# A change to a kernel

A Trainium2 kernel in Tile for eight cores. Each change is traced through the code before it is run; then its result is given, and at the end why.

## The inputs

From the reference program:

~~~python
kernel_name = 'mk_flamingo_gated_d1_seqx_r4_aeed24'
~~~

The reference program's inputs, by name, type and shape, before any split over the cores:

~~~text
x: bfloat16 [16, 256, 256]
ctx_1024: bfloat16 [16, 256, 256]
g_xattn: bfloat16 [1]
g_ffn: bfloat16 [1]
L0_xattn_w_q: bfloat16 [256, 256]
L0_xattn_b_q: bfloat16 [256]
L0_xattn_w_k: bfloat16 [256, 256]
L0_xattn_b_k: bfloat16 [256]
L0_xattn_w_v: bfloat16 [256, 256]
L0_xattn_b_v: bfloat16 [256]
L0_xattn_w_o: bfloat16 [256, 256]
L0_xattn_b_o: bfloat16 [256]
L0_ffn_conf_w: bfloat16 [8, 256]
L0_ffn_conf_b: bfloat16 [8]
L0_ffn_gate_w: bfloat16 [8, 1024, 256]
L0_ffn_up_w: bfloat16 [8, 1024, 256]
L0_ffn_down_w: bfloat16 [8, 256, 1024]
L0_ffn_wealth: bfloat16 [8]
~~~

## The kernel

This version passes the check below. Parts that the changes do not touch are left out, as marked.

~~~python
import concourse.bass as bass
import concourse.tile as tile
from concourse import dve_ops, mybir
BF = mybir.dt.bfloat16
F16 = mybir.dt.float16
F32 = mybir.dt.float32
I32 = mybir.dt.int32
U32 = mybir.dt.uint32
ALU = mybir.AluOpType
ACTF = mybir.ActivationFunctionType
AX = mybir.AxisListType
PSUM = bass.MemoryType.PSUM
ENGS = [mybir.EngineType.PE, mybir.EngineType.Activation, mybir.EngineType.DVE]
GROUPS = [list(range(8))]
ALL8 = ("core_a", "core_b", "hbm")
def input_shard_spec():
    return {
        "x": (ALL8, None, None),
        "ctx_1024": (ALL8, None, None),
        "L0_ffn_gate_w": (None, ALL8, None),
        "L0_ffn_up_w": (None, ALL8, None),
        "L0_ffn_down_w": (None, None, ALL8),
    }
def kernel(tc, ins, outs):
    nc = tc.nc
    from contextlib import ExitStack
    with ExitStack() as es:
        sb = es.enter_context(tc.tile_pool(name="sb", bufs=1))
        es.enter_context(tc.manual_schedule(engines=set(ENGS) | {mybir.EngineType.Pool}))
        es1 = es.enter_context(ExitStack())
        p1 = es1.enter_context(tc.tile_pool(name="p1", bufs=1))
        wk = es1.enter_context(tc.tile_pool(name="wk", bufs=2))
        def row(ap):
            return ap.rearrange("(o n) -> o n", o=1)
        x_sb = sb.tile([128, 4, 256], BF, name="x_sb")
        ctx_sb = p1.tile([128, 4, 256], BF, name="ctx_sb")
        wnat = {n: p1.tile([128, 2, 256], BF, name=f"wnat_{n}") for n in "qkvo"}
        gate_sb = p1.tile([128, 8, 256], BF, name="gate_sb")
        up_sb = p1.tile([128, 8, 256], BF, name="up_sb")
        down_sb = p1.tile([128, 8, 2, 128], BF, name="down_sb")
        def load_w(eng, n):
            eng.dma_start(out=wnat[n][:], in_=ins[f"L0_xattn_w_{n}"][:].rearrange("(o p) d -> p o d", p=128))
# ... lines 43 to 46 left out
        misc = sb.tile([1, 32], BF, name="misc")
        nc.vector.memset(misc[:], 0.0)
        conf_sb = sb.tile([8, 256], BF, name="conf_sb")
        brow = {}
        for n in ("q", "k"):
            brow[n] = sb.tile([1, 16, 32], BF, name=f"brow_{n}")
# ... lines 53 to 56 left out
        table = sb.tile([1, 2], F32, name="table")
# ... lines 58 to 65 left out
        bocol = sb.tile([128, 2], BF, name="bocol")
        nc.sync.dma_start(out=bocol[:], in_=ins["L0_xattn_b_o"][:].rearrange("(c p) -> p c", p=128))
        brow["o"] = sb.tile([1, 1, 256], BF, name="brow_o")
        nc.sync.dma_start(out=brow["o"][:, 0, :], in_=row(ins["L0_xattn_b_o"][:]))
        ball = p1.tile([128, 1, 256], BF, name="ball")
        nc.sync.dma_start(out=ball[:, 0, :], in_=row(ins["L0_xattn_b_v"][:]).to_broadcast([128, 256]))
        load_w(nc.sync, "o")
        nc.scalar.dma_start(out=gate_sb[:], in_=ins["L0_ffn_gate_w"][:].rearrange("e p d -> p e d"))
        nc.sync.dma_start(out=up_sb[:], in_=ins["L0_ffn_up_w"][:].rearrange("e p d -> p e d"))
        nc.sync.dma_start(out=down_sb[:], in_=ins["L0_ffn_down_w"][:].rearrange("e (o p) i -> p e o i", p=128))
        identf = sb.tile([128, 128], F32, name="identf")
        ident = sb.tile([128, 128], BF, name="ident")
        nc.gpsimd.memset(identf[:], 0.0)
        nc.gpsimd.affine_select(out=identf[:], in_=identf[:], compare_op=ALU.not_equal, fill=1.0, base=0, pattern=[[-1, 128]], channel_multiplier=1)
        ones = sb.tile([1, 128], BF, name="ones")
        nc.vector.memset(ones[:], 1.0)
        onesf = sb.tile([1, 128], F32, name="onesf")
        nc.vector.memset(onesf[:], 1.0)
        mhalf = sb.tile([128, 2], F32, name="mhalf")
        nc.vector.memset(mhalf[:], -0.5)
        wT = {}
        for n in ("q", "k"):
            wT[n] = p1.tile([128, 2, 16, 32], BF, name=f"wT_{n}")
            nc.vector.memset(wT[n][:], 0.0)
        va, mpad = [], []
        for b in range(2):
            va.append(p1.tile([128, 2, 16, 17], BF, name=f"va{b}"))
            nc.gpsimd.memset(va[b][:, :, :, 16:17], 1.0)
            mpad.append(p1.tile([128, 2, 16, 32], BF, name=f"mpad{b}"))
            nc.vector.memset(mpad[b][:], 0.0)
        nc.vector.tensor_copy(out=ident[:], in_=identf[:])
        iota8 = sb.tile([128, 2, 2, 8], F32, name="iota8")
        nc.gpsimd.iota(iota8[:], pattern=[[0, 2], [0, 2], [1, 8]], base=0, channel_multiplier=0, allow_small_or_imprecise_dtypes=True)
        pre = sb.tile([128, 4, 16], F32, name="pre")
        nc.gpsimd.memset(pre[:], 0.0)
        slots = sb.tile([128, 1024], F16, name="slots")
        nc.gpsimd.iota(slots[:], pattern=[[1, 1024]], base=1, channel_multiplier=0, allow_small_or_imprecise_dtypes=True)
        onesb = sb.tile([128, 128], BF, name="onesb")
        nc.gpsimd.memset(onesb[:], 1.0)
        tri = sb.tile([128, 128], BF, name="tri")
        nc.gpsimd.affine_select(out=tri[:], in_=onesb[:], compare_op=ALU.is_gt, fill=0.0, base=0, pattern=[[1, 128]], channel_multiplier=-1)
        all_w = [sb.tile([128, 8, 1536], BF, name=f"all_w{k}") for k in range(4)]
        with tc.tile_pool(name="ps1", bufs=1, space=PSUM) as ps:
            def pE(shape=(128, 512), dt=F32):
                return ps.tile(list(shape), dt, name="pE", tag="E", bufs=3)
            def pM():
                return ps.tile([128, 2, 256], F32, name="pM", tag="M", bufs=3)
            def pX(shape, dt=F32):
                return ps.tile(list(shape), dt, name="pX", tag="X", bufs=1)
            def ln_stats(src):
                st = wk.tile([128, 2, 6], F32, name="ln_st", tag="ln_st")
                mv = wk.tile([128, 2, 2], F32, name="ln_mv", tag="ln_mv")
                rs = wk.tile([128, 2], F32, name="ln_rs", tag="ln_rs")
                for i in range(2):
                    nc.vector.bn_stats(out=st[:, i, :], in_=src[:, i, :])
                for i in range(2):
                    nc.vector.bn_aggr(out=mv[:, i, :], in_=st[:, i, :])
                nc.vector.tensor_scalar(rs[:], mv[:, :, 1], 1e-5, None, ALU.add)
                nc.gpsimd.tensor_tensor(out=rs[:], in0=rs[:], in1=mhalf[:], op=ALU.pow)
                return mv, rs
            def turn_tokens(dst, src, b):
                pt = pE((128, 2, 256), BF)
                for qt in range(2):
                    for ib in range(2):
                        nc.tensor.transpose(pt[:, ib, qt * 128:(qt + 1) * 128], src[:, 2 * b + qt, ib * 128:(ib + 1) * 128], ident[:])
                nc.scalar.copy(out=dst[:, :, b * 256:(b + 1) * 256], in_=pt[:])
            def turn_w(n, pt):
                for ib in range(2):
                    for ob in range(2):
                        nc.tensor.transpose(pt[:, ib, ob * 128:(ob + 1) * 128], wnat[n][:, ob, ib * 128:(ib + 1) * 128], ident[:])
                if n in ("q", "k"):
                    nc.vector.tensor_copy(out=wT[n][:, :, :, 0:16], in_=pt[:].rearrange("p i (h d) -> p i h d", d=16))
                else:
                    wT[n] = p1.tile([128, 2, 256], BF, name=f"wT_{n}")
                    nc.scalar.copy(out=wT[n][:], in_=pt[:])
            xn = p1.tile([128, 4, 256], BF, name="xn")
            xT = p1.tile([128, 2, 512], BF, name="xT")
            xnT = p1.tile([128, 2, 512], BF, name="xnT")
            ctxT = p1.tile([128, 2, 512], BF, name="ctxT")
            qp = p1.tile([128, 4, 512], BF, name="qp")
            kp = p1.tile([128, 4, 512], BF, name="kp")
# ... lines 147 to 151 left out
            for b in range(2):
                mv, rs = stats[b]
                for i in range(2):
                    nc.vector.tensor_scalar(xn[:, 2 * b + i, :], x_sb[:, 2 * b + i, :], mv[:, i, 0:1], rs[:, i:i + 1], ALU.subtract, ALU.mult)
            turn_w("k", pE((128, 2, 256), BF))
            turn_w("q", pE((128, 2, 256), BF))
            pcol = pX((128, 8))
            for i, n in enumerate(("q", "k")):
                for g in range(4):
                    nc.tensor.matmul(pcol[:, i * 4 + g:i * 4 + g + 1], lhsT=brow[n][:, g * 4:(g + 1) * 4, :].rearrange("p h d -> p (h d)"), rhs=ones[:, 0:1], start=True, stop=True)
            bcol = sb.tile([128, 8], F32, name="bcol")
            nc.vector.tensor_scalar(bcol[:, 0:4], pcol[:, 0:4], 0.25, None, ALU.mult)
            nc.vector.tensor_copy(out=bcol[:, 4:8], in_=pcol[:, 4:8])
            for b in range(2):
                turn_tokens(xnT, xn, b)
            def proj(n, g, src):
                pe = pE()
                for ib in range(2):
                    nc.tensor.matmul(pe[:], lhsT=wT[n][:, ib, g * 4:(g + 1) * 4, :].rearrange("p h d -> p (h d)"), rhs=src[:, ib, :], start=(ib == 0), stop=(ib == 1))
                if n == "q":
                    nc.scalar.activation(out=qp[:, g, :], in_=pe[:], func=ACTF.Identity, bias=bcol[:, g:g + 1], scale=0.25)
                else:
                    nc.vector.tensor_scalar(kp[:, g, :], pe[:], bcol[:, 4 + g:5 + g], None, ALU.add)
            def proj_v(b):
                pv = pE((128, 2, 256))
                for kt in range(2):
                    for ib in range(2):
                        nc.tensor.matmul(pv[:, kt, :], lhsT=ctxT[:, ib, b * 256 + kt * 128:b * 256 + (kt + 1) * 128], rhs=wT["v"][:, ib, :], start=(ib == 0), stop=(ib == 1))
                nc.vector.tensor_tensor(out=va[b][:, :, :, 0:16], in0=pv[:].rearrange("p t (h d) -> p t h d", d=16),
                                        in1=ball[:].to_broadcast([128, 2, 256]).rearrange("p t (h d) -> p t h d", d=16), op=ALU.add)
            my_w = [p1.tile([128, 1536], BF, name=f"my_w{k}") for k in range(4)]
            def turn_expert(e, copy):
                pt = pE((128, 768), BF)
                for ib in range(2):
                    nc.tensor.transpose(pt[:, ib * 128:(ib + 1) * 128], gate_sb[:, e, ib * 128:(ib + 1) * 128], ident[:])
                for ib in range(2):
                    nc.tensor.transpose(pt[:, 256 + ib * 128:256 + (ib + 1) * 128], up_sb[:, e, ib * 128:(ib + 1) * 128], ident[:])
                for ib in range(2):
                    nc.tensor.transpose(pt[:, 512 + ib * 128:512 + (ib + 1) * 128], down_sb[:, e, ib, :], ident[:])
                copy(out=my_w[e // 2][:, (e % 2) * 768:(e % 2 + 1) * 768], in_=pt[:])
            mpads, pms, qas, pxs, pas, atts = {}, {}, {}, {}, {}, {}
            def at(i):
                return i // 4, i % 4, slice((i // 4) * 256, (i // 4 + 1) * 256)
            def scores(i, jp):
                b, g, bq = at(i)
                for j in (2 * jp, 2 * jp + 1):
                    pms[i, j] = pM()
                for qt in range(2):
                    for j in (2 * jp, 2 * jp + 1):
                        r = slice(32 * j, 32 * j + 32)
                        nc.tensor.matmul(pms[i, j][:, qt, :], lhsT=qp[r, g, b * 256 + qt * 128:b * 256 + (qt + 1) * 128], rhs=kp[r, g, bq], start=True, stop=True)
            def rowmax(i, j):
                b, g, bq = at(i)
                nc.vector.tensor_reduce(out=mpad[b][:, :, g * 4 + j, 16:17].rearrange("p t o -> p (t o)"), in_=pms.pop((i, j))[:], axis=AX.X, op=ALU.max, negate=True)
            def turn_max(i):
                b, g, bq = at(i)
                mt = pX((128, 256), BF)
                for qt in range(2):
                    nc.tensor.transpose(mt[:, qt * 128:(qt + 1) * 128], mpad[b][:, qt, g * 4:(g + 1) * 4, :].rearrange("p h d -> p (h d)"), ident[:])
                qas[i] = mt
            def shift_q(i):
                b, g, bq = at(i)
                mt = qas[i]
                qas[i] = wk.tile([128, 256], BF, name="qa", tag="qa")
                nc.vector.tensor_tensor(out=qas[i][:], in0=mt[:], in1=qp[:, g, bq], op=ALU.add)
            def exps(i, jp):
                b, g, bq = at(i)
                pes = {j: pE((128, 2, 256)) for j in (2 * jp, 2 * jp + 1)}
                for kb in range(2):
                    for j in pes:
                        r = slice(32 * j, 32 * j + 32)
                        nc.tensor.matmul(pes[j][:, kb, :], lhsT=kp[r, g, b * 256 + kb * 128:b * 256 + (kb + 1) * 128], rhs=qas[i][r, :], start=True, stop=True)
                for j in pes:
                    pxs[i, j] = wk.tile([128, 2, 256], BF, name="pexp", tag="pexp", bufs=8)
                    nc.scalar.activation(out=pxs[i, j][:], in_=pes[j][:], func=ACTF.Exp)
            def weighted(i):
                b, g, bq = at(i)
                if g % 2 == 0:
                    pas[i // 2] = ps.tile([128, 2, 2, 4, 17], F32, name="pa", tag="P", bufs=1)
                pa = pas[i // 2]
                for j in range(4):
                    px = pxs.pop((i, j))
                    for qt in range(2):
                        for kb in range(2):
                            nc.tensor.matmul(pa[:, g % 2, qt, j, :], lhsT=px[:, kb, qt * 128:(qt + 1) * 128], rhs=va[b][:, kb, g * 4 + j, :], start=(kb == 0), stop=(kb == 1))
            def normalise(i):
                b, g, bq = at(i)
                pa = pas[i // 2]
                if g == 1:
                    atts[b] = p1.tile([128, 2, 256], BF, name=f"att{b}")
                rc = wk.tile([128, 2, 2, 4, 1], F32, name="rc", tag="rc")
                nc.vector.reciprocal(out=rc[:], in_=pa[:, :, :, :, 16:17])
                for qt in range(2):
                    nc.vector.tensor_tensor(
                        out=atts[b][:, qt, (g - 1) * 64:(g + 1) * 64].rearrange("p (a h d) -> p a h d", a=2, d=16),
                        in0=pa[:, :, qt, :, 0:16], in1=rc[:, :, qt].to_broadcast([128, 2, 4, 16]), op=ALU.mult)
            cst = {}
            def split3(src, n):
                parts = sb.tile([128, 3, 2, 8], BF, name=f"{n}_parts")
                rest = sb.tile([128, 2, 8], F32, name=f"{n}_rest")
                nc.gpsimd.tensor_copy(out=parts[:, 0], in_=src)
                nc.gpsimd.tensor_tensor(out=rest[:], in0=src, in1=parts[:, 0], op=ALU.subtract)
                nc.gpsimd.tensor_copy(out=parts[:, 1], in_=rest[:])
                nc.gpsimd.tensor_tensor(out=parts[:, 2], in0=rest[:], in1=parts[:, 1], op=ALU.subtract)
                return parts
            def prep0():
                miscf = sb.tile([1, 32], F32, name="miscf")
                nc.scalar.copy(out=miscf[:], in_=misc[:])
                conf_f = sb.tile([8, 256], F32, name="conf_f")
                nm = sb.tile([8, 1], F32, name="nm")
                nc.scalar.activation(out=conf_f[:], in_=conf_sb[:], func=ACTF.Copy, accum_out=nm[:])
                nc.gpsimd.tensor_scalar(nm[:], nm[:], 1.0 / 256.0, None, ALU.mult)
                nc.gpsimd.tensor_scalar(conf_f[:], conf_f[:], nm[:], None, ALU.subtract)
                cst.update(miscf=miscf, conf_f=conf_f)
            def prep1():
                pm = pX((128, 32))
                nc.tensor.matmul(pm[:], lhsT=onesf[:], rhs=cst["miscf"][:], start=True, stop=True)
                tg = sb.tile([128, 2], F32, name="tg")
                nc.scalar.activation(out=tg[:], in_=pm[:, 0:2], func=ACTF.Tanh)
                cbw = sb.tile([128, 2, 8], F32, name="cbw")
                nc.scalar.copy(out=cbw[:, 0, :], in_=pm[:, 8:16])
                nc.scalar.activation(out=cbw[:, 1, :], in_=pm[:, 16:24], func=ACTF.Copy, scale=0.5)
                cst.update(tg=tg, cbw=cbw)
            def prep2():
                pc = pX((128, 2, 8))
                for ib in range(2):
                    nc.tensor.transpose(pc[:, ib, :], cst["conf_f"][:, ib * 128:(ib + 1) * 128], identf[0:8, 0:8])
                confT = sb.tile([128, 2, 8], F32, name="confT")
                nc.scalar.copy(out=confT[:], in_=pc[:])
                cst.update(confp=split3(confT[:], "conf"))
            def prep3():
                pw = pX((128, 7, 8))
                for db in range(2):
                    for i, (ob, n) in enumerate((ob, n) for ob in range(2) for n in range(3)):
                        nc.tensor.matmul(pw[:, db, :], lhsT=wnat["o"][:, ob, db * 128:(db + 1) * 128], rhs=cst["confp"][:, n, ob, :], start=(i == 0), stop=(i == 5))
                for t in range(4):
                    for i, (ib, n) in enumerate((ib, n) for ib in range(2) for n in range(3)):
                        nc.tensor.matmul(pw[:, 2 + t, :], lhsT=xT[:, ib, t * 128:(t + 1) * 128], rhs=cst["confp"][:, n, ib, :], start=(i == 0), stop=(i == 5))
                for i, (ib, n) in enumerate((ib, n) for ib in range(2) for n in range(3)):
                    nc.tensor.matmul(pw[:, 6, :], lhsT=bocol[:, ib:ib + 1].to_broadcast([128, 128]), rhs=cst["confp"][:, n, ib, :], start=(i == 0), stop=(i == 5))
                lx = sb.tile([128, 7, 8], F32, name="lx")
                nc.scalar.copy(out=lx[:], in_=pw[:])
                lb = sb.tile([128, 1, 8], F32, name="lb")
                nc.scalar.activation(out=lb[:, 0, :], in_=pw[:, 6, :], func=ACTF.Copy, scale=cst["tg"][:, 0:1])
                cst.update(wcp=split3(lx[:, 0:2, :], "wc"))
                nc.gpsimd.tensor_tensor(out=lx[:, 2:6, :], in0=lx[:, 2:6, :], in1=lb[:].to_broadcast([128, 4, 8]), op=ALU.add)
                cst.update(lx=lx[:, 2:6, :])
            def prep4():
                turn_w("o", pX((128, 2, 256), BF))
            x1 = sb.tile([128, 4, 256], F32, name="x1")
            xb = sb.tile([128, 4, 256], BF, name="xb")
            w12 = sb.tile([128, 4, 2], F32, name="w12")
            oh = sb.tile([128, 4, 2, 8], BF, name="oh")
            sel = sb.tile([128, 4, 8], BF, name="sel")
            warm = sb.tile([128, 2], F32, name="warm")
            aTs, lns, tops, pos_, pts = {}, {}, {}, {}, {}
            def out0(b, halves=(0, 1)):
                if halves[0] == 0:
                    pts[b] = pX((128, 2, 256), BF)
                    aTs[b] = wk.tile([128, 2, 256], BF, name="aT", tag="aT")
                for ib in halves:
                    for qt in range(2):
                        nc.tensor.transpose(pts[b][:, ib, qt * 128:(qt + 1) * 128], atts[b][:, qt, ib * 128:(ib + 1) * 128], ident[:])
                nc.scalar.copy(out=aTs[b][:, halves[0]:halves[-1] + 1], in_=pts[b][:, halves[0]:halves[-1] + 1])
            def out1(b, between=None):
                po = ps.tile([128, 2, 256], F32, name="po", tag="P", bufs=1) if b == 0 else pM()
                ts = slice(2 * b, 2 * b + 2)
                nc.tensor.matmul(po[:], lhsT=ones[:], rhs=brow["o"][:].to_broadcast([1, 2, 256]), start=True, stop=False)
                if between:
                    between()
                for qt in range(2):
                    for ib in range(2):
                        nc.tensor.matmul(po[:, qt, :], lhsT=aTs[b][:, ib, qt * 128:(qt + 1) * 128], rhs=wT["o"][:, ib, :], start=False, stop=(qt == 1 and ib == 1))
                def rest():
                    nc.vector.scalar_tensor_tensor(out=x1[:, ts, :], in0=po[:], scalar=cst["tg"][:, 0:1], in1=x_sb[:, ts, :], op0=ALU.mult, op1=ALU.add)
                return rest
            def out1s(b):
                lns[b] = ln_stats(x1[:, 2 * b:2 * b + 2, :])
            def out2a(b):
                tg, cbw, lx = cst["tg"], cst["cbw"], cst["lx"]
                ts = slice(2 * b, 2 * b + 2)
                pl = pX((128, 2, 8)) if b == 0 else ps.tile([128, 2, 8], F32, name="pl", tag="P", bufs=1)
                for i in range(2):
                    for m, (ib, n) in enumerate((ib, n) for ib in range(2) for n in range(3)):
                        nc.tensor.matmul(pl[:, i, :], lhsT=aTs[b][:, ib, i * 128:(i + 1) * 128], rhs=cst["wcp"][:, n, ib, :], start=(m == 0), stop=(m == 5))
                bids = wk.tile([128, 2, 8], F32, name="bids", tag="bids")
                tops[b] = bids
                def rest():
                    mv, rs = lns[b]
                    nc.vector.scalar_tensor_tensor(out=bids[:], in0=pl[:], scalar=tg[:, 0:1], in1=lx[:, ts, :], op0=ALU.mult, op1=ALU.add)
                    for i in range(2):
                        nc.vector.scalar_tensor_tensor(out=bids[:, i, :], in0=bids[:, i, :], scalar=rs[:, i:i + 1], in1=cbw[:, 0, :], op0=ALU.mult, op1=ALU.add)
                    nc.scalar.activation(out=bids[:], in_=bids[:], func=ACTF.Tanh, scale=0.5)
                    if b == 0:
                        second_norm(b, nc.gpsimd)
                return rest
            def second_norm(b, eng):
                mv, rs = lns[b]
                for i in range(2):
                    eng.tensor_scalar(xb[:, 2 * b + i, :], x1[:, 2 * b + i, :], mv[:, i, 0:1], rs[:, i:i + 1], ALU.subtract, ALU.mult)
            def out3(b):
                tg, cbw = cst["tg"], cst["cbw"]
                bids = tops[b]
                ts = slice(2 * b, 2 * b + 2)
                nc.vector.scalar_tensor_tensor(out=bids[:], in0=bids[:], scalar=1.0, in1=cbw[:, 1:2, :].to_broadcast([128, 2, 8]), op0=ALU.add, op1=ALU.mult)
                top = wk.tile([128, 2, 8], F32, name="top", tag="top")
                idx = wk.tile([128, 2, 8], U32, name="idx", tag="idx")
                for i in range(2):
                    nc.vector.max(out=top[:, i, :], in_=bids[:, i, :])
                for i in range(2):
                    nc.vector.max_index(out=idx[:, i, :], in_max=top[:, i, :], in_values=bids[:, i, :])
                idxf = wk.tile([128, 2, 2, 1], F32, name="idxf", tag="idxf")
                nc.vector.tensor_copy(out=idxf[:], in_=idx[:, :, 0:2].rearrange("p t (k o) -> p t k o", o=1))
                nc.vector.tensor_tensor(out=oh[:, ts], in0=iota8[:], in1=idxf[:].to_broadcast([128, 2, 2, 8]), op=ALU.is_equal)
                nc.vector.tensor_tensor(out=sel[:, ts, :], in0=oh[:, ts, 0, :], in1=oh[:, ts, 1, :], op=ALU.add)
                dw = sb.tile([128, 2, 1], F32, name=f"dw{b}")
                nc.vector.tensor_tensor(out=dw[:], in0=top[:, :, 1:2], in1=top[:, :, 0:1], op=ALU.subtract)
                nc.scalar.activation(out=dw[:], in_=dw[:], func=ACTF.Exp)
                if b == 1:
                    second_norm(b, nc.vector)
                    nc.scalar.activation(out=warm[:], in_=dw[:, :, 0], func=ACTF.Silu)
                def weights():
                    nc.vector.tensor_scalar(w12[:, ts, 0:1], dw[:], 1.0, None, ALU.add)
                    nc.vector.reciprocal(out=w12[:, ts, 0:1], in_=w12[:, ts, 0:1])
                    nc.vector.tensor_tensor(out=w12[:, ts, 1:2], in0=dw[:], in1=w12[:, ts, 0:1], op=ALU.mult)
                    nc.vector.tensor_scalar(w12[:, ts, :], w12[:, ts, :], tg[:, 1:2], None, ALU.mult)
                return weights
            prep0()
            for g in range(2):
# ... lines 381 to 390 left out
            rowmax(0, 2)
            turn_w("v", pE((128, 2, 256), BF))
            prep1()
            for e in range(8):
                turn_expert(e, nc.scalar.copy if e % 2 else nc.vector.tensor_copy)
                if e == 1:
                    scores(1, 0)
                    rowmax(0, 3)
                if e == 0:
                    prep2()
                if e == 4:
                    rowmax(1, 0)
                if e == 7:
                    prep3()
            proj_v(0)
            proj_v(1)
# ... lines 407 to 410 left out
            fill = {3: prep4, 5: lambda: out0(0)}
            late = []
            def settle():
                while late:
                    late.pop(0)()
            for i in range(7):
# ... lines 417 to 427 left out
                rowmax(i + 1, 2)
                if i > 0 and i % 2 == 0:
                    normalise(i - 1)
                if i == 6:
# ... lines 432 to 453 left out
            normalise(7)
            weights0()
            last = out1(1, lambda: out0(1, (1,)))
            early = out2a(1)
            last()
            out1s(1)
            early()
            weights1 = out3(1)
            pn = pX((128, 8))
            for t in range(4):
                nc.tensor.matmul(pn[:], lhsT=onesb[:], rhs=sel[:, t, :], start=(t == 0), stop=(t == 3))
            prk = pE((128, 4, 8))
            nc.tensor.matmul(prk[:].rearrange("p t e -> p (t e)"), lhsT=tri[:], rhs=sel[:].rearrange("p t e -> p (t e)"), start=True, stop=False)
            for t in range(3):
                nc.tensor.matmul(prk[:, t + 1:4, :], lhsT=onesb[:], rhs=sel[:, t:t + 1, :].to_broadcast([128, 3 - t, 8]), start=False, stop=(t == 2))
            ns = sb.tile([128, 16], I32, name="ns")
            nc.vector.tensor_scalar(ns[:, 0:8], pn[:], 1.0, None, ALU.max)
            rk = sb.tile([128, 4, 8], F32, name="rk")
            nc.vector.scalar_tensor_tensor(out=rk[:], in0=prk[:], scalar=1.0, in1=sel[:], op0=ALU.add, op1=ALU.mult)
            nc.vector.tensor_copy(out=pre[:, 0, 8:16], in_=pn[:])
            why = "counts of 512 tokens, clamped to 1 or more, and their prefix sums"
            def load(i, lim, engines):
                return list(nc.values_load_multi_w_load_instructions(ns[0:1, 4 * i:4 * i + 4], engines=engines, min_val=lim[0], max_val=lim[1], skip_runtime_bounds_check_because=why)[1])
            num = load(0, (1, 512), ENGS) + load(1, (1, 512), ENGS)
            regs = {}
            for eng in (nc.vector, nc.tensor, nc.scalar):
                regs[eng] = [eng.shape_register(e) for e in range(8)]
                for e in range(0, 8, 4):
                    eng.move_shape(regs[eng][e:e + 4], [[(1, num[e + i])] for i in range(4)])
        es1.close()
        p2 = es.enter_context(tc.tile_pool(name="p2", bufs=1, reuse_waits="tile"))
        w2 = es.enter_context(tc.tile_pool(name="w2", bufs=2, reuse_waits="tile"))
        with tc.tile_pool(name="ps2", bufs=1, space=PSUM, reuse_waits="tile") as ps:
            ya = p2.tile([128, 1536], BF, name="ya")
            yb = p2.tile([128, 1536], BF, name="yb")
            yes = []
            for i in range(2):
                yes.append(p2.tile([128, 2, 512], BF, name=f"ye{i}"))
                nc.gpsimd.memset(yes[i][:], 0.0)
            picks, xgs = {}, {}
            yps = ps.tile([128, 2, 512], F32, name="yps", tag="y", bufs=1)
            def shaped(ap, eng, e):
                return ap.shape_from_register(regs[eng][e])
            def mark(e):
                picks[e] = w2.tile([128, 4, 512], BF, name="picks", tag="picks")
                for t in range(4):
                    nc.vector.tensor_scalar(shaped(picks[e][:, t, :], nc.vector, e), shaped(slots[:, 0:512], nc.vector, e), rk[:, t, e:e + 1], None, ALU.is_equal)
            def gather(e):
                px = [ps.tile([128, 512], F32, name="px", tag=tg_, bufs=3) for tg_ in "gu"]
                for t in range(4):
                    for ib in range(2):
                        nc.tensor.matmul(shaped(px[ib][:], nc.tensor, e), lhsT=xb[:, t, ib * 128:(ib + 1) * 128], rhs=shaped(picks[e][:, t, :], nc.tensor, e), start=(t == 0), stop=(t == 3))
                xgs[e] = w2.tile([128, 2, 512], BF, name="xg", tag="xg")
                nc.scalar.activation(out=shaped(xgs[e][:, 0, :], nc.scalar, e), in_=shaped(px[0][:], nc.scalar, e), func=ACTF.Copy)
                nc.vector.tensor_copy(out=shaped(xgs[e][:, 1, :], nc.vector, e), in_=shaped(px[1][:], nc.vector, e))
            wsel = p2.tile([128, 4, 1024], BF, name="wsel")
            wselT = p2.tile([128, 8, 512], BF, name="wselT")
            halves = {}
            def weigh(t, i):
                if i == 0:
                    halves[t] = w2.tile([128, 2, 1024], BF, name="half", tag="half", bufs=2)
                half = halves[t]
                nc.vector.tensor_scalar(half[:, i, :], slots[:], pos[:, t, i:i + 1], w12[:, t, i:i + 1], ALU.is_equal, ALU.mult)
                if i == 1:
                    nc.gpsimd.tensor_tensor(out=wsel[:, t, :], in0=half[:, 0, :], in1=half[:, 1, :], op=ALU.add)
            def turn(c):
                pt = ps.tile([128, 512], BF, name="pwT", tag="g", bufs=3)
                for t in range(4):
                    nc.tensor.transpose(pt[:, t * 128:(t + 1) * 128], wsel[:, t, c * 128:(c + 1) * 128], ident[:])
                nc.scalar.copy(out=wselT[:, c, :], in_=pt[:])
            mark(0)
            gather(0)
            off = []
            base = sb.tile([128, 1, 8], F32, name="base")
            place = sb.tile([128, 4, 1, 8], F32, name="place")
            pos = sb.tile([128, 4, 2], F32, name="pos")
            def places0():
                nc.vector.tensor_tensor(out=pre[:, 1, 8:16], in0=pre[:, 0, 7:15], in1=pre[:, 0, 6:14], op=ALU.add)
                nc.vector.tensor_tensor(out=pre[:, 2, 8:16], in0=pre[:, 1, 8:16], in1=pre[:, 1, 6:14], op=ALU.add)
                nc.vector.tensor_tensor(out=base[:, 0, :], in0=pre[:, 2, 8:16], in1=pre[:, 2, 4:12], op=ALU.add)
                nc.vector.tensor_copy(out=ns[:, 8:16], in_=base[:, 0, :])
                off.extend(load(2, (0, 1024), [mybir.EngineType.Pool]) + load(3, (0, 1024), [mybir.EngineType.Pool]))
            def places1():
                nc.vector.tensor_tensor(out=place[:, :, 0, :], in0=rk[:], in1=base[:].to_broadcast([128, 4, 8]), op=ALU.add)
                prod = sb.tile([128, 4, 2, 8], F32, name="prod")
                nc.vector.tensor_tensor(out=prod[:], in0=oh[:], in1=place[:].to_broadcast([128, 4, 2, 8]), op=ALU.mult)
                nc.vector.tensor_reduce(out=pos[:], in_=prod[:], axis=AX.X, op=ALU.add)
            pend = []
            def down(e, r, h):
                k, eo = e // 2, (e % 2) * 768
                for ob in range(2):
                    nc.tensor.matmul(shaped(yps[:, ob, :], nc.tensor, e), lhsT=all_w[k][:, r, eo + 512 + ob * 128:eo + 512 + (ob + 1) * 128], rhs=shaped(h[:], nc.tensor, e), start=(r == 0), stop=(r == 7))
                if r == 7:
                    ye = yes[e % 2]
                    nc.scalar.activation(out=shaped(ye[:, 0, :], nc.scalar, e), in_=shaped(yps[:, 0, :], nc.scalar, e), func=ACTF.Copy)
                    nc.vector.tensor_copy(out=shaped(ye[:, 1, :], nc.vector, e), in_=shaped(yps[:, 1, :], nc.vector, e))
                    nc.gpsimd.tensor_copy(out=ya[:, bass.ds(off[e], 512)], in_=ye[:, 0, :])
                    nc.gpsimd.tensor_copy(out=yb[:, bass.ds(off[e], 512)], in_=ye[:, 1, :])
            for e in range(8):
                k, eo = e // 2, (e % 2) * 768
                for r in range(8):
                    pg = ps.tile([128, 512], F32, name="pg", tag="g", bufs=3)
                    pu = ps.tile([128, 512], F32, name="pu", tag="u", bufs=3)
                    for ib in range(2):
                        nc.tensor.matmul(shaped(pg[:], nc.tensor, e), lhsT=all_w[k][:, r, eo + ib * 128:eo + (ib + 1) * 128], rhs=shaped(xgs[e][:, ib, :], nc.tensor, e), start=(ib == 0), stop=(ib == 1))
                    for ib in range(2):
                        nc.tensor.matmul(shaped(pu[:], nc.tensor, e), lhsT=all_w[k][:, r, eo + 256 + ib * 128:eo + 256 + (ib + 1) * 128], rhs=shaped(xgs[e][:, ib, :], nc.tensor, e), start=(ib == 0), stop=(ib == 1))
                    sg = w2.tile([128, 512], BF, name="sg", tag="sg", bufs=4)
                    nc.scalar.activation(out=shaped(sg[:], nc.scalar, e), in_=shaped(pg[:], nc.scalar, e), func=ACTF.Silu)
                    h = w2.tile([128, 512], BF, name="h", tag="h", bufs=6)
                    nc.vector.custom_op(dve_ops.TENSOR_MUL_SAT, out=shaped(h[:], nc.vector, e), in0=shaped(pu[:], nc.vector, e), in1=shaped(sg[:], nc.vector, e), s0=3e38, s1=-3e38)
                    pend.append((e, r, h))
                    keep = {2: 3, 3: 4, 4: 3}.get(r, 2)
                    while len(pend) > keep:
                        down(*pend.pop(0))
                    if r == 2 and e < 7:
                        mark(e + 1)
                    if r == 5 and e < 7:
                        gather(e + 1)
                    if e == 0 and r in (1, 3, 5):
                        (places0, places1, weights1)[r // 2]()
                    if e in (1, 2) and r % 2:
                        weigh(2 * e - 2 + r // 4, r // 2 % 2)
                    if e >= 4 and r in (3, 7):
                        turn(2 * (e - 4) + r // 4)
            while pend:
                down(*pend.pop(0))
            yn = p2.tile([128, 8, 2, 128], BF, name="yn")
            for c in range(8):
                pt = ps.tile([128, 2, 128], BF, name="pyn", tag="gu"[c % 2], bufs=3)
                for ob, y in enumerate((ya, yb)):
                    nc.tensor.transpose(pt[:, ob, :], y[:, c * 128:(c + 1) * 128], ident[:])
                if c % 2:
                    nc.scalar.copy(out=yn[:, c], in_=pt[:])
                else:
                    nc.vector.tensor_copy(out=yn[:, c], in_=pt[:])
            res = p2.tile([128, 4, 256], BF, name="res")
            for t in range(4):
                po = ps.tile([128, 256], F32, name="po", tag="gu"[t % 2], bufs=3)
                for c in range(8):
                    nc.tensor.matmul(po[:], lhsT=wselT[:, c, t * 128:(t + 1) * 128], rhs=yn[:, c].rearrange("p o d -> p (o d)"), start=(c == 0), stop=(c == 7))
                nc.vector.tensor_tensor(out=res[:, t, :], in0=po[:], in1=x1[:, t, :], op=ALU.add)
            every = p2.tile([128, 8, 1024], BF, name="every")
            with tc.collective(replica_groups=GROUPS, shared_outs=[every[:]], sems=1) as cc:
                inc = cc.remote_dma_broadcast_einops(every[:], res[:].rearrange("p t d -> p (t d)"), remote_sem=cc.sems[0], repeat="R p f -> S p R f")
                cc.wait_inc(cc.sems[0], inc, acquire=[every[:]])
            ov = outs[0][:].rearrange("(r b) (t p) d -> p r (b t) d", r=8, p=128)
            for r in range(8):
                eng = nc.sync if r % 2 == 0 else nc.scalar
                eng.dma_start(out=ov[:, r], in_=every[:, r, :].rearrange("p (t d) -> p t d", d=256))
~~~

## The check

Each version is built for the chip and then run in the instruction-level simulator with its race detector on. The run must end, and the outputs must be finite and agree with the reference within bounds. A version can fail by a data race, a semaphore race, a deadlock, NaN or inf, wrong values, a read of memory that it has not written, or a refusal by the build. The simulator fills memory that was never written with NaN and refuses most reads of bytes that still belong to an earlier tile. Tile gives a tile its slot at its first write; tiles of one tag take their slots in the order in which the code first writes them, while other ready work may be reordered; a deadlock over slots is found when the kernel is built.

## Change 1, to the kernel above

~~~diff
--- before.py
+++ after.py
@@ -96,10 +96,10 @@
         nc.vector.tensor_copy(out=ident[:], in_=identf[:])
         iota8 = sb.tile([128, 2, 2, 8], F32, name="iota8")
         nc.gpsimd.iota(iota8[:], pattern=[[0, 2], [0, 2], [1, 8]], base=0, channel_multiplier=0, allow_small_or_imprecise_dtypes=True)
-        pre = sb.tile([128, 4, 16], F32, name="pre")
+        pre = sb.tile([128, 2, 3, 16], F32, name="pre")
         nc.gpsimd.memset(pre[:], 0.0)
-        slots = sb.tile([128, 1024], F16, name="slots")
-        nc.gpsimd.iota(slots[:], pattern=[[1, 1024]], base=1, channel_multiplier=0, allow_small_or_imprecise_dtypes=True)
+        slots = sb.tile([128, 512], F16, name="slots")
+        nc.gpsimd.iota(slots[:], pattern=[[1, 512]], base=1, channel_multiplier=0, allow_small_or_imprecise_dtypes=True)
         onesb = sb.tile([128, 128], BF, name="onesb")
         nc.gpsimd.memset(onesb[:], 1.0)
         tri = sb.tile([128, 128], BF, name="tri")
@@ -371,11 +371,67 @@
                     second_norm(b, nc.vector)
                     nc.scalar.activation(out=warm[:], in_=dw[:, :, 0], func=ACTF.Silu)
                 def weights():
-                    nc.vector.tensor_scalar(w12[:, ts, 0:1], dw[:], 1.0, None, ALU.add)
-                    nc.vector.reciprocal(out=w12[:, ts, 0:1], in_=w12[:, ts, 0:1])
-                    nc.vector.tensor_tensor(out=w12[:, ts, 1:2], in0=dw[:], in1=w12[:, ts, 0:1], op=ALU.mult)
-                    nc.vector.tensor_scalar(w12[:, ts, :], w12[:, ts, :], tg[:, 1:2], None, ALU.mult)
+                    one = wk.tile([128, 2, 1], F32, name="one", tag="one")
+                    nc.gpsimd.memset(one[:], -1.0)
+                    nc.gpsimd.tensor_scalar(w12[:, ts, 0:1], dw[:], 1.0, None, ALU.add)
+                    nc.gpsimd.tensor_tensor(out=w12[:, ts, 0:1], in0=w12[:, ts, 0:1], in1=one[:], op=ALU.pow)
+                    nc.gpsimd.tensor_tensor(out=w12[:, ts, 1:2], in0=dw[:], in1=w12[:, ts, 0:1], op=ALU.mult)
+                    nc.gpsimd.tensor_scalar(w12[:, ts, :], w12[:, ts, :], tg[:, 1:2], None, ALU.mult)
                 return weights
+            rk = sb.tile([128, 4, 8], F32, name="rk")
+            pos = sb.tile([128, 4, 2], F32, name="pos")
+            ns = sb.tile([128, 4, 8], I32, name="ns")
+            cnt = sb.tile([128, 2, 8], F32, name="cnt")
+            base = sb.tile([128, 2, 1, 8], F32, name="base")
+            def rank(b):
+                ts = slice(2 * b, 2 * b + 2)
+                pn = pE((128, 2, 8))
+                for t in range(2):
+                    nc.tensor.matmul(pn[:, 1, :], lhsT=onesb[:], rhs=sel[:, 2 * b + t, :], start=(t == 0), stop=(t == 1))
+                for t in range(2 * b + 2):
+                    nc.tensor.matmul(pn[:, 0, :], lhsT=onesb[:], rhs=sel[:, t, :], start=(t == 0), stop=(t == 2 * b + 1))
+                prk = pM()[:, 0, 0:16].rearrange("p (t e) -> p t e", e=8)
+                nc.tensor.matmul(prk, lhsT=tri[:], rhs=sel[:, ts, :], start=True, stop=False)
+                for t in range(2 * b):
+                    nc.tensor.matmul(prk, lhsT=onesb[:], rhs=sel[:, t:t + 1, :].to_broadcast([128, 2, 8]), start=False, stop=False)
+                nc.tensor.matmul(prk[:, 1, :], lhsT=onesb[:], rhs=sel[:, 2 * b, :], start=False, stop=True)
+                if b == 1:
+                    nc.vector.tensor_scalar(ns[:, 0, :], pn[:, 0, :], 1.0, None, ALU.max)
+                nc.vector.scalar_tensor_tensor(out=rk[:, ts, :], in0=prk, scalar=1.0, in1=sel[:, ts, :], op0=ALU.add, op1=ALU.mult)
+                nc.vector.tensor_copy(out=pre[:, b, 0, 8:16], in_=pn[:, 1, :])
+            def place(b):
+                ts = slice(2 * b, 2 * b + 2)
+                add = lambda o, i, j: nc.gpsimd.tensor_tensor(out=o, in0=i, in1=j, op=ALU.add)
+                add(pre[:, b, 1, 8:16], pre[:, b, 0, 7:15], pre[:, b, 0, 6:14])
+                add(pre[:, b, 2, 8:16], pre[:, b, 1, 8:16], pre[:, b, 1, 6:14])
+                add(base[:, b, 0, :], pre[:, b, 2, 8:16], pre[:, b, 2, 4:12])
+                nc.gpsimd.tensor_copy(out=ns[:, 2 + b, :], in_=base[:, b, 0, :])
+                if b == 0:
+                    nc.gpsimd.tensor_copy(out=ns[:, 1, :], in_=pre[:, 0, 0, 8:16])
+                else:
+                    nc.gpsimd.tensor_tensor(out=base[:, 1, 0, :], in0=base[:, 1, 0, :], in1=pre[:, 0, 0, 8:16], op=ALU.subtract)
+                pl = wk.tile([128, 2, 1, 8], F32, name="pl", tag="pl")
+                prod = wk.tile([128, 2, 2, 8], F32, name="prod", tag="prod")
+                add(pl[:, :, 0, :], rk[:, ts, :], base[:, b].to_broadcast([128, 2, 8]))
+                nc.gpsimd.tensor_tensor(out=prod[:], in0=oh[:, ts], in1=pl[:].to_broadcast([128, 2, 2, 8]), op=ALU.mult)
+                for i in (4, 2, 1):
+                    add(prod[:, :, :, 0:i], prod[:, :, :, 0:i], prod[:, :, :, i:2 * i])
+                nc.gpsimd.tensor_copy(out=pos[:, ts, :], in_=prod[:, :, :, 0])
+            wselT = [sb.tile([128, 4, 256], BF, name=f"wselT{b}") for b in range(2)]
+            wsel = [sb.tile([128, 2, 512], BF, name=f"wsel{b}") for b in range(2)]
+            halves = {}
+            def weigh(b, t, k):
+                if k == 0:
+                    halves[b, t] = sb.tile([128, 2, 512], BF, name=f"half{t}", tag=f"half{t}")
+                half = halves[b, t]
+                nc.vector.tensor_scalar(half[:, k, :], slots[:], pos[:, 2 * b + t, k:k + 1], w12[:, 2 * b + t, k:k + 1], ALU.is_equal, ALU.mult)
+                if k == 1:
+                    nc.gpsimd.tensor_tensor(out=wsel[b][:, t, :], in0=half[:, 0, :], in1=half[:, 1, :], op=ALU.add)
+            def turn(b, cp, pt):
+                for c in range(2):
+                    for t in range(2):
+                        nc.tensor.transpose(pt[:, c, t * 128:(t + 1) * 128], wsel[b][:, t, (2 * cp + c) * 128:(2 * cp + c + 1) * 128], ident[:])
+                nc.scalar.copy(out=wselT[b][:, 2 * cp:2 * cp + 2, :], in_=pt[:])
             prep0()
             for g in range(2):
                 proj("k", g, ctxT)
@@ -396,18 +452,16 @@
                 if e == 1:
                     scores(1, 0)
                     rowmax(0, 3)
-                if e == 0:
-                    prep2()
                 if e == 4:
                     rowmax(1, 0)
-                if e == 7:
-                    prep3()
-            proj_v(0)
-            proj_v(1)
             with tc.collective(replica_groups=GROUPS, shared_outs=[w[:] for w in all_w], sems=4) as cc:
                 for k in range(4):
                     inc = cc.remote_dma_broadcast_einops(all_w[k][:], my_w[k][:], remote_sem=cc.sems[k], repeat="R p f -> S p R f")
                     cc.wait_inc(cc.sems[k], inc, acquire=[all_w[k][:]])
+            prep2()
+            proj_v(0)
+            proj_v(1)
+            prep3()
             fill = {3: prep4, 5: lambda: out0(0)}
             late = []
             def settle():
@@ -451,41 +505,40 @@
             out0(1, (0,))
             weights0 = out3(0)
             weighted(7)
+            rank(0)
             normalise(7)
             weights0()
             last = out1(1, lambda: out0(1, (1,)))
             early = out2a(1)
+            place(0)
             last()
             out1s(1)
             early()
             weights1 = out3(1)
-            pn = pX((128, 8))
-            for t in range(4):
-                nc.tensor.matmul(pn[:], lhsT=onesb[:], rhs=sel[:, t, :], start=(t == 0), stop=(t == 3))
-            prk = pE((128, 4, 8))
-            nc.tensor.matmul(prk[:].rearrange("p t e -> p (t e)"), lhsT=tri[:], rhs=sel[:].rearrange("p t e -> p (t e)"), start=True, stop=False)
-            for t in range(3):
-                nc.tensor.matmul(prk[:, t + 1:4, :], lhsT=onesb[:], rhs=sel[:, t:t + 1, :].to_broadcast([128, 3 - t, 8]), start=False, stop=(t == 2))
-            ns = sb.tile([128, 16], I32, name="ns")
-            nc.vector.tensor_scalar(ns[:, 0:8], pn[:], 1.0, None, ALU.max)
-            rk = sb.tile([128, 4, 8], F32, name="rk")
-            nc.vector.scalar_tensor_tensor(out=rk[:], in0=prk[:], scalar=1.0, in1=sel[:], op0=ALU.add, op1=ALU.mult)
-            nc.vector.tensor_copy(out=pre[:, 0, 8:16], in_=pn[:])
+            rank(1)
             why = "counts of 512 tokens, clamped to 1 or more, and their prefix sums"
             def load(i, lim, engines):
-                return list(nc.values_load_multi_w_load_instructions(ns[0:1, 4 * i:4 * i + 4], engines=engines, min_val=lim[0], max_val=lim[1], skip_runtime_bounds_check_because=why)[1])
-            num = load(0, (1, 512), ENGS) + load(1, (1, 512), ENGS)
+                vals = []
+                for j in range(2):
+                    vals += nc.values_load_multi_w_load_instructions(ns[0:1, i, 4 * j:4 * j + 4], engines=engines, min_val=lim[0], max_val=lim[1], skip_runtime_bounds_check_because=why)[1]
+                return vals
+            num = load(0, (1, 512), ENGS)
             regs = {}
             for eng in (nc.vector, nc.tensor, nc.scalar):
                 regs[eng] = [eng.shape_register(e) for e in range(8)]
                 for e in range(0, 8, 4):
                     eng.move_shape(regs[eng][e:e + 4], [[(1, num[e + i])] for i in range(4)])
+            weights1()
+            place(1)
+            weigh(0, 0, 0)
+            weigh(0, 0, 1)
+            weigh(0, 1, 0)
+            weigh(0, 1, 1)
         es1.close()
         p2 = es.enter_context(tc.tile_pool(name="p2", bufs=1, reuse_waits="tile"))
         w2 = es.enter_context(tc.tile_pool(name="w2", bufs=2, reuse_waits="tile"))
         with tc.tile_pool(name="ps2", bufs=1, space=PSUM, reuse_waits="tile") as ps:
-            ya = p2.tile([128, 1536], BF, name="ya")
-            yb = p2.tile([128, 1536], BF, name="yb")
+            yc = [p2.tile([128, 2, 768], BF, name=f"yc{b}") for b in range(2)]
             yes = []
             for i in range(2):
                 yes.append(p2.tile([128, 2, 512], BF, name=f"ye{i}"))
@@ -497,7 +550,7 @@
             def mark(e):
                 picks[e] = w2.tile([128, 4, 512], BF, name="picks", tag="picks")
                 for t in range(4):
-                    nc.vector.tensor_scalar(shaped(picks[e][:, t, :], nc.vector, e), shaped(slots[:, 0:512], nc.vector, e), rk[:, t, e:e + 1], None, ALU.is_equal)
+                    nc.vector.tensor_scalar(shaped(picks[e][:, t, :], nc.vector, e), shaped(slots[:], nc.vector, e), rk[:, t, e:e + 1], None, ALU.is_equal)
             def gather(e):
                 px = [ps.tile([128, 512], F32, name="px", tag=tg_, bufs=3) for tg_ in "gu"]
                 for t in range(4):
@@ -506,38 +559,10 @@
                 xgs[e] = w2.tile([128, 2, 512], BF, name="xg", tag="xg")
                 nc.scalar.activation(out=shaped(xgs[e][:, 0, :], nc.scalar, e), in_=shaped(px[0][:], nc.scalar, e), func=ACTF.Copy)
                 nc.vector.tensor_copy(out=shaped(xgs[e][:, 1, :], nc.vector, e), in_=shaped(px[1][:], nc.vector, e))
-            wsel = p2.tile([128, 4, 1024], BF, name="wsel")
-            wselT = p2.tile([128, 8, 512], BF, name="wselT")
-            halves = {}
-            def weigh(t, i):
-                if i == 0:
-                    halves[t] = w2.tile([128, 2, 1024], BF, name="half", tag="half", bufs=2)
-                half = halves[t]
-                nc.vector.tensor_scalar(half[:, i, :], slots[:], pos[:, t, i:i + 1], w12[:, t, i:i + 1], ALU.is_equal, ALU.mult)
-                if i == 1:
-                    nc.gpsimd.tensor_tensor(out=wsel[:, t, :], in0=half[:, 0, :], in1=half[:, 1, :], op=ALU.add)
-            def turn(c):
-                pt = ps.tile([128, 512], BF, name="pwT", tag="g", bufs=3)
-                for t in range(4):
-                    nc.tensor.transpose(pt[:, t * 128:(t + 1) * 128], wsel[:, t, c * 128:(c + 1) * 128], ident[:])
-                nc.scalar.copy(out=wselT[:, c, :], in_=pt[:])
             mark(0)
             gather(0)
-            off = []
-            base = sb.tile([128, 1, 8], F32, name="base")
-            place = sb.tile([128, 4, 1, 8], F32, name="place")
-            pos = sb.tile([128, 4, 2], F32, name="pos")
-            def places0():
-                nc.vector.tensor_tensor(out=pre[:, 1, 8:16], in0=pre[:, 0, 7:15], in1=pre[:, 0, 6:14], op=ALU.add)
-                nc.vector.tensor_tensor(out=pre[:, 2, 8:16], in0=pre[:, 1, 8:16], in1=pre[:, 1, 6:14], op=ALU.add)
-                nc.vector.tensor_tensor(out=base[:, 0, :], in0=pre[:, 2, 8:16], in1=pre[:, 2, 4:12], op=ALU.add)
-                nc.vector.tensor_copy(out=ns[:, 8:16], in_=base[:, 0, :])
-                off.extend(load(2, (0, 1024), [mybir.EngineType.Pool]) + load(3, (0, 1024), [mybir.EngineType.Pool]))
-            def places1():
-                nc.vector.tensor_tensor(out=place[:, :, 0, :], in0=rk[:], in1=base[:].to_broadcast([128, 4, 8]), op=ALU.add)
-                prod = sb.tile([128, 4, 2, 8], F32, name="prod")
-                nc.vector.tensor_tensor(out=prod[:], in0=oh[:], in1=place[:].to_broadcast([128, 4, 2, 8]), op=ALU.mult)
-                nc.vector.tensor_reduce(out=pos[:], in_=prod[:], axis=AX.X, op=ALU.add)
+            POOL = [mybir.EngineType.Pool]
+            n0, off0, off1 = load(1, (0, 256), POOL), load(2, (0, 512), POOL), load(3, (0, 512), POOL)
             pend = []
             def down(e, r, h):
                 k, eo = e // 2, (e % 2) * 768
@@ -547,8 +572,8 @@
                     ye = yes[e % 2]
                     nc.scalar.activation(out=shaped(ye[:, 0, :], nc.scalar, e), in_=shaped(yps[:, 0, :], nc.scalar, e), func=ACTF.Copy)
                     nc.vector.tensor_copy(out=shaped(ye[:, 1, :], nc.vector, e), in_=shaped(yps[:, 1, :], nc.vector, e))
-                    nc.gpsimd.tensor_copy(out=ya[:, bass.ds(off[e], 512)], in_=ye[:, 0, :])
-                    nc.gpsimd.tensor_copy(out=yb[:, bass.ds(off[e], 512)], in_=ye[:, 1, :])
+                    nc.gpsimd.tensor_copy(out=yc[0][:, :, bass.ds(off0[e], 256)], in_=ye[:, :, 0:256])
+                    nc.gpsimd.tensor_copy(out=yc[1][:, :, bass.ds(off1[e], 256)], in_=ye[:, :, bass.ds(n0[e], 256)])
             for e in range(8):
                 k, eo = e // 2, (e % 2) * 768
                 for r in range(8):
@@ -570,29 +595,31 @@
                         mark(e + 1)
                     if r == 5 and e < 7:
                         gather(e + 1)
-                    if e == 0 and r in (1, 3, 5):
-                        (places0, places1, weights1)[r // 2]()
-                    if e in (1, 2) and r % 2:
-                        weigh(2 * e - 2 + r // 4, r // 2 % 2)
-                    if e >= 4 and r in (3, 7):
-                        turn(2 * (e - 4) + r // 4)
+                    if e == 1 and r in (3, 7):
+                        turn(0, r // 4, ps.tile([128, 2, 256], BF, name="pwT", tag="g", bufs=3))
+                    if e in (2, 3) and r in (3, 7):
+                        weigh(1, e - 2, r // 4)
+                    if e == 5 and r in (3, 7):
+                        turn(1, r // 4, ps.tile([128, 2, 256], BF, name="pwT", tag="g", bufs=3))
             while pend:
                 down(*pend.pop(0))
-            yn = p2.tile([128, 8, 2, 128], BF, name="yn")
-            for c in range(8):
-                pt = ps.tile([128, 2, 128], BF, name="pyn", tag="gu"[c % 2], bufs=3)
-                for ob, y in enumerate((ya, yb)):
-                    nc.tensor.transpose(pt[:, ob, :], y[:, c * 128:(c + 1) * 128], ident[:])
-                if c % 2:
-                    nc.scalar.copy(out=yn[:, c], in_=pt[:])
-                else:
-                    nc.vector.tensor_copy(out=yn[:, c], in_=pt[:])
             res = p2.tile([128, 4, 256], BF, name="res")
-            for t in range(4):
-                po = ps.tile([128, 256], F32, name="po", tag="gu"[t % 2], bufs=3)
-                for c in range(8):
-                    nc.tensor.matmul(po[:], lhsT=wselT[:, c, t * 128:(t + 1) * 128], rhs=yn[:, c].rearrange("p o d -> p (o d)"), start=(c == 0), stop=(c == 7))
-                nc.vector.tensor_tensor(out=res[:, t, :], in0=po[:], in1=x1[:, t, :], op=ALU.add)
+            for b in range(2):
+                yn = p2.tile([128, 2, 2, 256], BF, name=f"yn{b}")
+                for cp in range(2):
+                    pt = ps.tile([128, 2, 256], BF, name="pyn", tag="gu"[cp], bufs=3)
+                    for c in range(2):
+                        for ob in range(2):
+                            nc.tensor.transpose(pt[:, c, ob * 128:(ob + 1) * 128], yc[b][:, ob, (2 * cp + c) * 128:(2 * cp + c + 1) * 128], ident[:])
+                    if cp:
+                        nc.scalar.copy(out=yn[:, cp], in_=pt[:])
+                    else:
+                        nc.vector.tensor_copy(out=yn[:, cp], in_=pt[:])
+                for t in range(2):
+                    po = ps.tile([128, 256], F32, name="po", tag="gu"[t], bufs=3)
+                    for c in range(4):
+                        nc.tensor.matmul(po[:], lhsT=wselT[b][:, c, t * 128:(t + 1) * 128], rhs=yn[:, c // 2, c % 2, :], start=(c == 0), stop=(c == 3))
+                    nc.vector.tensor_tensor(out=res[:, 2 * b + t, :], in0=po[:], in1=x1[:, 2 * b + t, :], op=ALU.add)
             every = p2.tile([128, 8, 1024], BF, name="every")
             with tc.collective(replica_groups=GROUPS, shared_outs=[every[:]], sems=1) as cc:
                 inc = cc.remote_dma_broadcast_einops(every[:], res[:].rearrange("p t d -> p (t d)"), remote_sem=cc.sems[0], repeat="R p f -> S p R f")
~~~

### Trace

1. Hunks in order.
   - `pre` becomes [128,2,3,16] F32 and `slots` 512 wide in F16.
   - `weights()` moves to GpSimd with a new `wk` tile `one`.
   - This hunk declares the `sb` tiles `rk`, `pos`, `ns` [128,4,8], `cnt`, `base`, `wselT0/1`, `wsel0/1`, `half0/1`. New functions: `rank` (tags E and M), `place`, `weigh`, `turn`.
   - `prep2`, `prep3` and `proj_v` move behind the weight collective.
   - `rank(0)`, `place(0)`, `rank(1)`, `place(1)` and four `weigh(0,..)` calls enter phase 1. The old X and E tiles for `pn` and `prk` go.
   - Three Pool loads replace one; `yc[b]` [128,2,768] replaces `ya`/`yb`. The output stage runs per batch on tags g and u.

2. `rank(0)` banks. `pn[:, 1, :]` runs start/stop over t=0,1. Then `pn[:, 0, :]` starts and clears the bank's bits. Does that harm column group 1? The PSUM page of the Trainium skill says `first_mm` clears bits, not data, and group 1 gets no later matmul, so its sums stay. For b=0, `pn[:, 0, :]` is written and unread. For b=1 it sums t=0..3, which gives the full count for `ns[:, 0, :]`.

3. `prk`. The `tri` matmul starts over 16 columns. b=0: `range(0)` is empty, then `prk[:, 1, :]` adds tile 0's counts. b=1: tiles 0 and 1 are added to both columns by `to_broadcast([128, 2, 8])`, then tile 2 to column 1. Every later write has start=False on bits already set, so it adds. The ranks equal the old global ranks, and `rk` is 1-based on selected entries.

4. Prefix sums. `pre[:, b, 0, 8:16]` holds counts c. Row 1 gives c[e-1]+c[e-2], row 2 adds two more, and `base` adds row 2 at `4:12`. Columns 0..7 are zero from the memset, so the result is an exclusive prefix. Row index 3 of the old shape had no use; three rows are enough.

5. Is position in batch 1 right, given a global rank? `ns[:, 3, :]` is copied from `base` before `base[:, 1] -= pre[:, 0, 0, 8:16]`. Then pos = (n0 + local rank) + off1 - n0 = off1 + local rank, at most 512. `place(0)` uses off0 + rank, as batch 0's ranks start at 1. `slots` runs 1..512, exact in F16, so both match column pos-1.

6. The tree `for i in (4, 2, 1)` adds 4:8 to 0:4, then 2:4, then 1:2; in-place outputs equal in0 exactly. `prod[..., 0]` is the sum over eight experts, of which `oh` keeps one. Shapes: `pl` [128,2,1,8] broadcast to [128,2,2,8] matches `oh[:, ts]`. GpSimd touches SBUF only in all of these; `rank` does the PSUM reads on VectorE.

7. GpSimd chains: each operation uses the same partitions, so each Q7 core reads what it wrote; Tile also tracks the dependencies between instructions. `pos` reaches VectorE in `weigh` as a cross-engine dependency that Tile waits on.

8. `weights()`: `w12[:, ts, 0:1]` = 1+dw, then power -1 from `one` = -1.0. dw is exp of a value ≤ 0, so the base lies in [1,2] and the power is finite. The second weight is dw times the first, then both are scaled by the `tg` column. Shapes [128,2,1] agree. `one` comes from `wk`; is a call made after `es1.close()`? `weights0()` and `weights1()` both stand before it.

9. `yc` bounds. off0 ≤ 512 and 512+256 = 768, the width. n0 ≤ 256 because each of 256 tokens picks an expert once; `ye` read at 256+256 = 512, in bounds. First trip e=0: off0=0 writes columns 0..255; e=1 starts at n0[0] ≤ 256, leaving no gap and overwriting the surplus. Middle e=4 is the same. Last e=7: off0+n0 = 512, so columns 0..511 are all written. The reads `(2 * cp + c) * 128` end at 512. Batch 1 reads `ye` from n0[e], where its own tokens begin, at most 256 of them.

10. Is surplus in `ye` unwritten memory? Both `ye` tiles are memset whole, and later register-shaped writes leave only finite old values. Surplus beyond the last expert falls at columns ≥ 512, never read.

11. `weigh`/`turn`. `weigh(0,t,k)` writes both halves, then GpSimd sums them into `wsel[0]`. For b=1, e=2 and r=3,7 give (0,0),(0,1); e=3 gives (1,0),(1,1). `half0` is given again under the same tag with one buffer: its prior readers, the GpSimd adds, are long queued and depend on nothing later. `turn(0,0)` and `turn(0,1)` at e=1 fill `wselT[0]` chunks 0..3; e=5 does so for b=1 after its weights. Each `pt` is 2x256x2 = 1024 bytes, one bank.

12. Output stage. `yn[:, cp]` takes `pt` [128,2,256] with `ob` in the inner halves, so `yn[:, c // 2, c % 2, :]` is slot chunk c by 256 features. `wselT[b][:, c, t*128..]` contracts over slots. c runs 0..3 with start at 0 and stop at 3. Residual `x1[:, 2 * b + t, :]` matches the token tile.

13. PSUM slots in phase 1: E 3, M 3, X 1, P 1 make eight banks, unchanged. Can `rank(0)` block? Its E tile follows `exps` tiles drained by ScalarE, and M tiles are freed by `rowmax`. `rank(0)`'s VectorE reads come before `normalise(7)`, and its matmuls after `weighted(7)`, neither needing `normalise(7)`. `out1(1)` then takes another M tile and `out2a(1)` takes P after `normalise(7)`. No cycle appears in the printed lines. Phase 2 has g 3, u 3, y two banks.

14. Moved preparations. `prep2` needs `conf_f` from `prep0`; `prep3` needs `confp`, `tg`, `xT` and `bocol`, all earlier. GpSimd's `split3` may now sit behind the collective's wait, but all `my_w` writes precede the collective, so no core withholds its send for `prep2`. `lx` and `wcp` exist before the loop and so before `out2a`. The loop's middle lines are left out.

15. SBUF phase 1: `sb` about 128,100 bytes (12,288 of it for `wselT`, `wsel`, `half`), `p1` 62,080, `wk` about 12,400: near 202,600, about 202,900 with padding, against about 208 KiB. Phase 2: `p2` 32,768 and `w2` 22,528 are less than the freed phase 1 space.

16. Registers. Pool loads 8 `n0`, 8 `off0` and 8 `off1`, 24 where 8 stood. The Trainium skill does not state a register count, so this remains open. `ns` rows 1 to 3 are written by GpSimd in `place(0)` and `place(1)` before those loads. `cnt` is never written or read, so it never takes data.

17. Weighing: no printed line yields a race, a wrong number or an unwritten read. The riskiest new access is `ye[:, :, bass.ds(n0[e], 256)]` into `yc[1]`; it is closed by `load(1, (0, 256), POOL)`, the 512-wide memset of `ye`, and the subtraction in `place(1)`. The residual risk is Pool registers and the unprinted middle of the loop. The forecast is that the version passes.

Verdict before the run: it passes the check (chance of passing: 80 in 100).

### Result

The version passed the check.

## Why change 1 passed

A near version deadlocked:

~~~text
concourse.bass_interp.DeadlockException: Deadlock detected!
Tile pX_1044 (needed by I-1045, InstMatmult from kernel.py::390) is waiting for a slot of tag 'X' of pool 'ps1' (bufs=1); all of that tag's slots are held by pX_1009.
If the tiles on a line above must be live at the same time, raise bufs= for their tag or give some of them another tag.
Core 0, ins I-1046, InstMatmult from kernel.py::390 deadlocked waiting for instruction I-1045, InstMatmult from kernel.py::390 to start in instruction I-1046
Core 0, ins I-1047, InstMatmult from kernel.py::392 deadlocked waiting for instruction I-1046, InstMatmult from kernel.py::390 to start in instruction I-1047
[cut]
~~~

From that version to this one:

~~~diff
--- before.py
+++ after.py
@@ -386,5 +386,5 @@
             def rank(b):
                 ts = slice(2 * b, 2 * b + 2)
-                pn = pX((128, 2, 8)) if b == 0 else pE((128, 2, 8))
+                pn = pE((128, 2, 8))
                 for t in range(2):
                     nc.tensor.matmul(pn[:, 1, :], lhsT=onesb[:], rhs=sel[:, 2 * b + t, :], start=(t == 0), stop=(t == 1))
~~~

The easiest place to break is the PSUM slot of `pn` in `rank(0)`. Just before it, `out0(1, (0,))` takes the single slot of tag X for `pts[1]` and fills one half. The other half comes from `last = out1(1, lambda: out0(1, (1,)))`, which reads the half of `atts[1]` that `normalise(7)` writes. Both stand after `rank(0)`, so `pts[1]` stays live across it.

The line that keeps this right is `pn = pE((128, 2, 8))`: tag E has three slots, whose earlier `exps` tiles are drained by reads that do not depend on `rank(0)`.

The near version had `pX((128, 2, 8)) if b == 0`. The message shows `pX_1044`, needed by I-1045 in the `pn[:, 1, :]` matmul, waiting for tag X with `bufs=1`, held by `pX_1009`. That is `pts[1]`: the tag has one slot, and no line between `out0(1, (0,))` and `rank(0)` takes another X tile. Its last transposes come later in TensorE's program order than the waiting matmul, so the slot cannot be freed. I-1046 and I-1047 queue behind I-1045.

The deciding rule, from the message and the code, is that a single-slot tag cannot serve a new tile while the old one still awaits accesses that the same engine issues behind the new tile's first write.

On a chip. No chip run of this version is shown, and a pass in the simulator leaves that open.

The trace in hindsight. The forecast was right. Step 13 decided it through the E and M slots, but did not name `pts[1]` as live in tag X across `rank(0)`, so the real risk is only partly closed.

Step 1, "Three Pool loads replace one": two `load` calls on Pool stood before, `load(2, ..)` and `load(3, ..)`, of four values each; three of eight replace them. Step 16's 24 against 8 is right.

Step 14, "may now sit behind the collective's wait": `cc.wait_inc` itself by default executes nothing and holds no engine; later accesses of the acquired `all_w` wait.

The byte sums of step 15, before padding, recount correctly. The pass settles step 16's register doubt for the build. Steps 13 and 14 rested partly on the loop's left-out lines.

To carry over. When a new PSUM tile is placed between two partial fills of an earlier tile, check that its tag has a slot free without the earlier tile's remaining same-engine instructions, above all where the tag has `bufs=1`.
